# A change to a kernel

A Trainium2 kernel in raw Bass. Each change is traced through the code before it is run; then its result is given, and at the end why.

## The inputs

From the reference program:

~~~python
kernel_name = 'mk_flamingo_gated_d4_seqx_r8_0c566b'
~~~

The reference program's inputs, by name, type and shape:

~~~text
x: float32 [4, 512, 128]
ctx_1024: float32 [4, 32, 128]
mask_1x1xSxS2_ik0: int32 [1, 1, 512, 32]
g_xattn: float32 [4]
g_ffn: float32 [4]
L0_xattn_Wq: float32 [128, 128]
L0_xattn_bq: float32 [128]
L0_xattn_Aq: float32 [8, 128]
L0_xattn_Bq: float32 [128, 8]
L0_xattn_Wk: float32 [128, 128]
L0_xattn_bk: float32 [128]
L0_xattn_Ak: float32 [8, 128]
L0_xattn_Bk: float32 [128, 8]
L0_xattn_Wv: float32 [128, 128]
L0_xattn_bv: float32 [128]
L0_xattn_Av: float32 [8, 128]
L0_xattn_Bv: float32 [128, 8]
L0_xattn_Wo: float32 [128, 128]
L0_xattn_bo: float32 [128]
L0_xattn_Ao: float32 [8, 128]
L0_xattn_Bo: float32 [128, 8]
L0_ffn_gate_w: float32 [32, 128]
L0_ffn_gate_bias: float32 [32]
L0_ffn_expert_gate: float32 [32, 64, 128]
L0_ffn_expert_up: float32 [32, 64, 128]
L0_ffn_expert_down: float32 [32, 128, 64]
L0_ffn_shared_gate: float32 [128, 128]
L0_ffn_shared_up: float32 [128, 128]
L0_ffn_shared_down: float32 [128, 128]
L1_xattn_Wq: float32 [128, 128]
L1_xattn_bq: float32 [128]
L1_xattn_Wk: float32 [128, 128]
L1_xattn_bk: float32 [128]
L1_xattn_Wv: float32 [128, 128]
L1_xattn_bv: float32 [128]
L1_xattn_Wo: float32 [128, 128]
L1_xattn_bo: float32 [128]
L1_ffn_router_w: float32 [8, 128]
L1_ffn_w_fc: float32 [8, 128, 512]
L1_ffn_b_fc: float32 [8, 512]
L1_ffn_w_proj: float32 [8, 512, 128]
L1_ffn_b_proj: float32 [8, 128]
L2_xattn_weight: float32 [128, 128]
L2_xattn_kp_w: float32 [128, 128]
L2_xattn_kp_b: float32 [128]
L2_ffn_gate_w: bfloat16 [32, 128]
L2_ffn_bias: float32 [32]
L2_ffn_W1: bfloat16 [32, 128, 64]
L2_ffn_W3: bfloat16 [32, 128, 64]
L2_ffn_W2: bfloat16 [32, 64, 128]
L2_ffn_sw1: bfloat16 [64, 128]
L2_ffn_sw3: bfloat16 [64, 128]
L2_ffn_sw2: bfloat16 [128, 64]
L3_xattn_Wk: float32 [128, 128]
L3_xattn_Wv: float32 [128, 128]
L3_xattn_bv: float32 [128]
L3_xattn_Wq: float32 [128, 128]
L3_xattn_bq: float32 [128]
L3_xattn_Wo: float32 [128, 128]
L3_xattn_bo: float32 [128]
L3_ffn_router_w: float32 [128, 16]
L3_ffn_expert_bias: float32 [16]
L3_ffn_shared_w1: float32 [1, 128, 512]
L3_ffn_shared_w2: float32 [1, 128, 512]
L3_ffn_shared_w3: float32 [1, 512, 128]
L3_ffn_routed_w1: float32 [16, 128, 128]
L3_ffn_routed_w2: float32 [16, 128, 128]
L3_ffn_routed_w3: float32 [16, 128, 128]
~~~

## The kernel

This version passes the check below. Parts that the changes do not touch are left out, as marked.

~~~python
from contextlib import ExitStack
import concourse.bass as bass
import numpy as np
from concourse import mybir
F32 = mybir.dt.float32
F32R = mybir.dt.float32r
BF16 = mybir.dt.bfloat16
I32 = mybir.dt.int32
ALU = mybir.AluOpType
ACT = mybir.ActivationFunctionType
AX = mybir.AxisListType.X
B, S, D = 4, 512, 128
TB = S // 128
KEYS = 32
HEADS, DK = 16, 8
# ... lines 16 to 19 left out
N_EXP = [32, 8, 32, 16]
# ... lines 21 to 28 left out
C_ID, C_HEAD, C_TRI, C_SEL, C_SEL16, C_SEL8, C_DFT = 0, 128, 144, 272, 304, 320, 328
FWD_RE_E, FWD_IM_E, FWD_RE_O, FWD_IM_O, W_IM_E, W_RE_E2, INV_RE_E, INV_IM_E, INV_RE_O, INV_IM_O = 0, 2, 4, 6, 8, 9, 10, 12, 14, 16
N_DFT = 18
C_ALL = C_DFT + N_DFT * 128
# ... lines 33 to 61 left out
    def link(self, ins):
        self.n += 1
        ins.then_inc(self.sem, 1)
        self.eng.wait_ge(self.sem, self.n)
def build(nc, a, out, stages=8):
    with ExitStack() as ctx:
        def sb(name, shape, dt=F32):
            return ctx.enter_context(nc.sbuf_tensor(name, shape, dt))
        def sem(name):
            return ctx.enter_context(nc.semaphore(name))
        psum = ctx.enter_context(nc.psum_tensor("psum", [128, 8, 512], F32))
        bank = [psum[:, i, :] for i in range(8)]
        G, U, W, ACC, T = bank[0:2], bank[2:4], bank[4:6], bank[6], bank[7]
        const = sb("const", [128, C_ALL])
        ident = const[:, C_ID:C_ID + 128]
        headmask = const[:, C_HEAD:C_HEAD + HEADS]
# ... lines 78 to 81 left out
        ones_row = sb("ones_row", [1, 128])
# ... lines 83 to 87 left out
        xn = sb("xn", [128, B * TB, D])
        xt = sb("xt", [128, 2, S])
# ... lines 90 to 96 left out
        hb = sb("hb", [128, 4, 512])
# ... lines 98 to 100 left out
        wk = sb("wk", [128, 6, 512])
        g_all = sb("g_all", [128, 8])
        tg = sb("tg", [128, 8])
# ... lines 104 to 109 left out
        bcol = sb("bcol", [128, 9])
# ... lines 111 to 117 left out
        mask_add = sb("mask_add", [128, TB, KEYS], BF16)
        anykeep = sb("anykeep", [128, TB])
        stats = sb("stats", [128, TB, 6])
        mv = sb("mv", [128, TB, 2])
        veps = sb("veps", [128, TB])
        rstd = sb("rstd", [128, TB])
# ... lines 124 to 131 stand in the diff
        t8 = sb("t8", [128, TB, 8])
# ... lines 133 to 147 left out
        d_x = [sem(f"d_x{b}") for b in range(B)]
# ... lines 149 to 156 stand in the diff
        wk_flat = wk[:, :, :].rearrange("p a c -> p (a c)")
        KEYS0 = KEYS + S
        p0 = [wk_flat[:, 0:544], wk_flat[:, 544:1088]]
        pt0 = [wk_flat[:, 1088:1600], wk_flat[:, 1600:2112]]
# ... lines 161 to 166 stand in the diff
        ctx_nat = hb[:, 2, 0:128]
        kpw_nat = hb[:, 3, 0:128]
# ... lines 169 to 179 left out
        early = const[:, C_DFT:]
        v0c = early[0:KEYS, 0:512].rearrange("p (b d) -> p b d", b=B)
# ... lines 182 to 188 stand in the diff
            return t[:, :].rearrange("p (k c) -> p k c", k=4)
# ... lines 190 to 219 left out
        QN = {l: quads_nat(l) for l in (1, 2, 3)}
        QBASE = {1: NQ0, 2: NQ0 + len(QN[1]), 3: NQ0 + len(QN[1]) + len(QN[2])}
# ... lines 222 to 233 left out
        def quad(r):
# ... lines 235 to 238 left out
            layer = 1 if r < QBASE[2] else 2 if r < QBASE[3] else 3
# ... lines 240 to 245 stand in the diff
            return CB[l] + b * NC[l] + c
        def softmax_num(l, b):
            return b if l == 1 else 16 + b
# ... lines 249 to 254 stand in the diff
                return None
# ... lines 256 to 259 left out
        def _(sp):
# ... lines 261 to 267 stand in the diff
                sp.dma_start(x[:, TB * b:TB * b + TB, :], a["x"][b].rearrange("(k p) d -> p k d", p=128)).then_inc(d_x[b], 16)
            for r in range(NQ):
                if r == QBASE[2]:
                    sp.wait_ge(q["x_done"], min(12, 4 * stages))
# ... lines 272 to 274 left out
                dst = stage[:, r % 2, :]
# ... lines 276 to 280 left out
                if layer == 2:
                    dst = dst.bitcast(BF16)[:, 0:512]
                src = QL0[r][0] if layer == 0 else QN[layer][r - QBASE[layer]][0]
                if len(src.shape) == 3:
                    dst = dst.rearrange("p (c i) -> p c i", c=src.shape[1])
# ... lines 286 to 318 left out
        def _(pool):
# ... lines 320 to 336 left out
            def rsqrt(n):
                pool.wait_ge(q["veps_set"], n + 1)
                pool.tensor_tensor(rstd[:, :], veps[:, :], neghalf[:, :], ALU.pow).then_inc(q["rstd_set"], 1)
            def split_low(r):
# ... lines 341 to 343 left out
                    pool.sem_inc(q["stage_used"], 1)
                    return
                src = stage[:, r % 2, :].rearrange("p (c h) -> p c h", c=4)
                pool.tensor_tensor(wb_lo[:, slot:slot + 4, :], src, wb_hi[:, slot:slot + 4, :].bitcast(F32),
                                   ALU.subtract).then_inc(q["stage_used"], 1)
            def low(l, b, c):
                k = knum(l, b, c)
# ... lines 351 to 374 stand in the diff
                    pool.tensor_copy(wa_hi[:, 48:51, :], sw_t[:, :, :]).then_inc(q["shared2"], 1)
                for b in range(B):
                    for c in range(NC[l]):
# ... lines 378 to 383 stand in the diff
        @block.scalar
        def _(act):
            for dst, src in SMALL:
                act.dma_start(dst, src).then_inc(d_small, 16)
# ... lines 388 to 390 left out
            act.activation(rw_hi[:, :], rw[:, :], ACT.Copy).then_inc(q["prep_act"], 1)
            def weights0(r):
                act.wait_ge(q["l0w_ps"], r + 1)
                slot, n, _ = quad(r)
# ... lines 395 to 404 stand in the diff
                i = softmax_num(l, b)
# ... lines 406 to 427 stand in the diff
                act.activation(xt_hi[:, b % 2, :], T[:, :], ACT.Copy).then_inc(q["xhi_done"], 1)
            def pre_score(l, b):
                act.wait_ge(q["logits_ps"], fnum(l, b))
                E = N_EXP[l]
                src = T[:, 0:TB * E].rearrange("p (k e) -> p k e", k=TB)
                if l == 1:
                    act.wait_ge(q["rsm_sub"], b + 1)
                    act.activation(rt[:, :, 0:E], rt[:, :, 0:E], ACT.Exp).then_inc(q["score_done"], 1)
                else:
                    act.activation(rt[:, :, 0:E], src, ACT.Sigmoid).then_inc(q["score_done"], 1)
            def pre_comb(l, b):
                rows = 3 * N_EXP[l]
                act.wait_ge(q["combt_ps"], fnum(l, b))
                act.activation(comb_t[0:rows, b % 2, :], T[:, :].bitcast(BF16)[0:rows, 0:S], ACT.Copy).then_inc(q["combt_done"], 1)
            def unit(l, b, c):
# ... lines 443 to 446 left out
                if l == 1:
                    act.activation(hb[:, k % 4, :], bank[k % 4][:, :], ACT.Gelu_apprx_tanh,
                                   bias=bfc[:, c:c + 1]).then_inc(q["sg_done"], 1)
# ... lines 450 to 491 left out
            for s in range(stages):
                l = s // 2
                if s == 0:
# ... lines 495 to 498 left out
                    for i in range(16):
# ... lines 500 to 502 left out
                        if i < 12:
                            if i % 4 == 0:
                                xf(0, i // 4 + 1)
# ... lines 506 to 512 stand in the diff
                            softmax_exp(l, b)
                        if b >= 1:
                            prob_t(l, b - 1)
                        if b + 2 < B and b + 2 >= 2:
# ... lines 517 to 534 stand in the diff
                    for i in range(5):
                        act.wait_ge(q["w_ps"], i + 1)
                        act.activation(wk[:, i, :], bank[1 + i][:, :], ACT.Copy).then_inc(q["w_sb"], 1)
                    for i in range(2):
# ... lines 539 to 546 stand in the diff
                            unit(l, b, c)
# ... lines 548 to 553 left out
                            if b + 1 < B:
                                if c == XHI_AT:
                                    pre_x(l, b + 1)
                                if c == SCORE_AT:
# ... lines 558 to 563 stand in the diff
                    high(l, B - 1, NC[l] - 1)
                    out_t(l, B - 1)
        @block.tensor
        def _(pe):
            t_uses = [0]
# ... lines 569 to 572 left out
            def mm(o, l, r, start, stop):
                return pe.matmul(o, l, r, start=start, stop=stop, skip_group_check=True)
# ... lines 575 to 578 left out
            b0, b1, b2, b3, b4, b5 = [bank[i] for i in range(6)]
            for j, src in enumerate((wnat[:, 0, :], wnat[:, 1, :], ctx_nat, wnat[:, 3, :])):
                last = pe.transpose(b0[:, 128 * j:128 * j + 128], src, ident)
            last.then_inc(q["prep_ps"], 1)
# ... lines 583 to 590 stand in the diff
            last.then_inc(q["prep_ps"], 1)
            pe.transpose(b4[:, 0:32], rw_nat[0:32, 0, :], ident[0:32, 0:32])
# ... lines 593 to 625 left out
            for r in range(NQ0):
# ... lines 627 to 631 left out
                last.then_inc(q["l0w_ps"], 1)
            pe.wait_ge(q["l0w_lo"], NQ0)
            def xt_in(s, b):
# ... lines 635 to 641 stand in the diff
                n = KW[l]
# ... lines 643 to 660 left out
            def values(l, b):
# ... lines 662 to 664 left out
                if b >= 2:
                    pe.wait_ge(q["x_done"], 4 * (2 * l) + b - 1)
                v = v3
# ... lines 668 to 718 stand in the diff
                use_t()
                E, off = N_EXP[l], (0, 32, 40, 72)[l]
                for k in range(TB):
                    o = T[:, E * k:E * k + E]
                    hi, lo = (t[:, b % 2, 128 * k:128 * k + 128] for t in (xt_hi, xt_lo))
                    rh, rl = rw_hi[:, off:off + E], rw_lo[:, off:off + E]
                    mm(o, lo, rl, True, False)
                    mm(o, lo, rh, False, False)
                    mm(o, hi, rl, False, False)
                    last = mm(o, hi, rh, False, True)
                last.then_inc(q["logits_ps"], 1)
# ... lines 730 to 735 left out
            def comb_in(l, b):
                rows = 3 * N_EXP[l]
# ... lines 738 to 780 left out
            def down(l, b, c):
# ... lines 782 to 784 left out
                if c == 0:
                    if fnum(l, b) > 4 * l + 1:
                        pe.wait_ge(q["outt_done"], fnum(l, b) - 1)
                    if l == 1:
                        for j in range(3):
                            mm(ACC[:, :], bproj_bf[:, j, :], comb_t[0:24, b % 2, :], j == 0, False)
                pe.wait_ge(q["hlo_done"], k + 1)
                mm(ACC[:, :], wh[:, s, :], h_hi[:, k % 3, :], c == 0 and l != 1, False)
# ... lines 793 to 842 left out
            for s in range(stages):
                l = s // 2
                if s == 0:
# ... lines 846 to 849 left out
                    for i in range(16):
# ... lines 851 to 855 left out
                        if i < 12:
                            if i % 4 == 0:
                                xt_in(0, i // 4 + 1)
                            else:
# ... lines 860 to 868 stand in the diff
                            xt_in(s, b + 2)
                            xf_base[(s, b + 2)] = t_uses[0]
# ... lines 871 to 873 left out
                        if b >= 1:
# ... lines 875 to 889 stand in the diff
# ... lines 890 to 907 left out
                else:
                    def pre(b, part):
# ... lines 910 to 913 left out
                        elif part == 2 and l == 2:
# ... lines 915 to 921 stand in the diff
# ... lines 922 to 924 left out
                    for b in range(B):
                        for c in range(NC[l]):
# ... lines 927 to 932 left out
                            if b + 1 < B:
# ... lines 934 to 939 stand in the diff
# ... lines 940 to 944 left out
            dve.tensor_copy(w0t[:, 1, :], bank[0][:, 128:256]).then_inc(ps, 1)
            dve.tensor_copy(ctxt, bank[0][:, 256:384]).then_inc(ps, 1)
# ... lines 947 to 952 stand in the diff
            dve.tensor_copy(bfc[:, :], bank[4][:, 128:160]).then_inc(ps, 1)
            dve.tensor_copy(bcol[:, :], bank[4][:, 160:169]).then_inc(ps, 1)
# ... lines 955 to 961 left out
            dve.scalar_tensor_tensor(w0, cols4(bank[6]), 2.0, w0t, ALU.mult, ALU.add).then_inc(ps, 1)
# ... lines 963 to 968 stand in the diff
            dve.tensor_tensor(v0row, bank[7][0:1, 128:256], bo[:, 0, :], ALU.add).then_inc(ps, 1)
            dve.tensor_scalar(kt1[:, 0, :], bank[7][:, 256:384], bcol[:, 4:5], None, ALU.add).then_inc(ps, 1)
            dve.tensor_scalar(kt1[:, 1, :], bank[7][:, 384:512], bcol[:, 5:6], None, ALU.add).then_inc(ps, 1)
# ... lines 972 to 976 left out
            sc = D ** -0.5
# ... lines 978 to 999 left out
                dve.sem_inc(q["stage_used"], 1)
            def norm(s, b):
                moments(s, b)
                scale_rows(s, b)
            def moments(s, b):
                if 4 * s + b:
                    dve.wait_ge(q["ln_done"], 4 * s + b)
                if s == 0:
                    dve.wait_ge(d_x[b], 16)
                else:
                    dve.wait_ge(q["x_done"], 4 * (s - 1) + b + 1)
                for k in range(TB):
                    last = dve.bn_stats(stats[:, k, :], x[:, TB * b + k, :])
                link(last)
                for k in range(TB):
                    last = dve.bn_aggr(mv[:, k, :], stats[:, k, :])
                link(last)
# ... lines 1017 to 1053 stand in the diff
            def lo_x(l, b):
                dve.wait_ge(q["xhi_done"], fnum(l, b))
                dve.tensor_tensor(xt_lo[:, b % 2, :], T[:, :], xt_hi[:, b % 2, :].bitcast(F32), ALU.subtract).then_inc(q["xlo_done"], 1)
                dve.wait_ge(q["xlo_done"], fnum(l, b))
                dve.sem_inc(q["T_free"], 1)
# ... lines 1059 to 1070 left out
            def route_shift(l, b):
                if l == 1:
                    E = N_EXP[l]
                    s_ = rt[:, :, 0:E]
                    dve.wait_ge(q["logits_ps"], fnum(l, b))
                    src = T[:, 0:TB * E].rearrange("p (k e) -> p k e", k=TB)
                    link(dve.tensor_reduce(wsum[:, :], src, AX, ALU.max))
                    dve.tensor_tensor(s_, src, wsum[:, :].unsqueeze(2).broadcast_to([128, TB, E]), ALU.subtract).then_inc(q["rsm_sub"], 1)
            def route(l, b):
                for part in (route_scores, route_groups, route_top, route_weigh):
                    part(l, b)
            def route_scores(l, b):
                E = N_EXP[l]
                s_ = rt[:, :, 0:E]
                c_ = ch[:, :, 0:E]
                if fnum(l, b) > 1:
                    dve.wait_ge(q["comb_done"], fnum(l, b) - 1)
                if l == 1:
                    dve.wait_ge(q["score_done"], fnum(l, b))
                    dve.sem_inc(q["T_free"], 1)
                    link(dve.tensor_reduce(wsum[:, :], s_, AX, ALU.add))
                    link(dve.reciprocal(wrec[:, :], wsum[:, :]))
                    link(dve.tensor_tensor(c_, s_, wrec[:, :].unsqueeze(2).broadcast_to([128, TB, E]), ALU.mult))
                    s_ = c_
                else:
                    dve.wait_ge(q["score_done"], fnum(l, b))
                    dve.sem_inc(q["T_free"], 1)
                    off = {0: 0, 2: 32, 3: 64}[l]
                    link(dve.tensor_tensor(c_, s_, rb[:, off:off + E].unsqueeze(1).broadcast_to([128, TB, E]), ALU.add))
# ... lines 1100 to 1124 left out
            def route_top(l, b):
                top(ch, N_EXP[l], TOP_K[l], mr)
            def route_weigh(l, b):
                E = N_EXP[l]
# ... lines 1129 to 1150 left out
            def route_end(l, b):
                E = N_EXP[l]
                m_, w_ = selm[:, :, 0:E], wsel[:, :, 0:E]
                if l == 2:
                    dve.wait_ge(q["cum_ps"], b + 1)
                    cum = T[:, 0:128].rearrange("p (k e) -> p k e", k=TB)
                    link(dve.tensor_scalar(m_, cum, CAPACITY + 0.5, None, ALU.is_lt))
                    dve.sem_inc(q["T_free"], 1)
                    link(dve.tensor_tensor(w_, w_, m_, ALU.mult))
                for j in range(2):
                    link(dve.tensor_copy(chl[:, :, E * j:E * j + E], w_))
                    rest = w_ if j == 0 else chl[:, :, 2 * E:3 * E]
                    last = dve.tensor_tensor(rest, w_, chl[:, :, E * j:E * j + E], ALU.subtract)
                    if j == 0:
                        link(last)
                last.then_inc(q["comb_done"], 1)
            def combt_free(l, b):
                dve.wait_ge(q["combt_done"], fnum(l, b))
                dve.sem_inc(q["T_free"], 1)
# ... lines 1170 to 1175 left out
                    dve.tensor_tensor(h, h, W[(k // 4) % 2][:, :], ALU.mult).then_inc(q["h_done"], 1)
# ... lines 1177 to 1180 left out
                    dve.tensor_tensor(h, h, W[k % 2][:, :], ALU.mult).then_inc(q["h_done"], 1)
                else:
                    dve.tensor_tensor(h, h, U[k % 2][:, :], ALU.mult).then_inc(q["h_done"], 1)
# ... lines 1184 to 1187 left out
            def probs0_out(i):
# ... lines 1189 to 1191 left out
                dve.tensor_copy(pt0[i % 2], W[i % 2][:, :]).then_inc(q["z_pt"], 1)
            def update0(i):
# ... lines 1194 to 1201 stand in the diff
                    dve.wait_ge(q["z_up"], i + 1)
                    dve.sem_inc(q["x_done"], 1)
            dve.wait_ge(q["act"], 1)
            for s in range(stages):
                l = s // 2
                if s == 0:
# ... lines 1208 to 1210 left out
                    for i in range(16):
# ... lines 1212 to 1216 left out
                        if i % 4 == 2 and i < 8:
# ... lines 1218 to 1225 stand in the diff
                            norm(s, b + 2)
# ... lines 1227 to 1229 left out
                        if b >= 1:
                            dve.wait_ge(q["pv_ps"], softmax_num(l, b))
                            update(s, b - 1, W[(b - 1) % 2], tg[:, l:l + 1])
# ... lines 1233 to 1256 stand in the diff
                    dve.tensor_tensor(hv[:, 0], blk[:, :, 0, :], blk[:, :, 2, :], ALU.add)
                    dve.tensor_tensor(hv[:, 1], blk[:, :, 1, :], blk[:, :, 3, :], ALU.add)
                    dve.tensor_tensor(hv[:, 2], blk[:, :, 0, :], blk[:, :, 2, :], ALU.subtract)
                    dve.tensor_tensor(hv[:, 3], blk[:, :, 1, :], blk[:, :, 3, :], ALU.subtract).then_inc(q["fft_in"], 1)
# ... lines 1261 to 1281 left out
                    for k in range(4):
                        o = xt[:, k % 2, :].rearrange("p (b d) -> p b d", b=B)
# ... lines 1284 to 1294 stand in the diff
                            mult(l, b, c)
                            if c == ADD_AT and b >= 1:
                                dve.wait_ge(q["outt_ps"], fnum(l, b - 1))
                                update(s, b - 1, T, tg[:, 4 + l:5 + l])
                                dve.wait_ge(q["x_done"], 4 * s + b)
                                dve.sem_inc(q["T_free"], 1)
                            if b + 1 < B:
# ... lines 1302 to 1317 left out
                                if c == WEIGH_AT:
# ... lines 1319 to 1324 stand in the diff
                    dve.sem_inc(q["T_free"], 1)
# ... lines 1326 to 1351 left out
~~~

## The check

Each version is built for the chip and then run in the instruction-level simulator with its race detector on. The run must end, and the outputs must be finite and agree with the reference within bounds. A version can fail by a data race, a semaphore race, a deadlock, NaN or inf, wrong values, a read of memory that it has not written, or a refusal by the build. The simulator fills memory that was never written with NaN and refuses most reads of bytes that still belong to an earlier tile. The race detector takes semaphore waits and drains, with what follows from them, as order. Queue order serves between TensorE's matmuls and transposes, except in the row-tile case below; on another engine it does not order a compute instruction's write after an earlier compute instruction's read, whatever the distance. It also counts as data races, when nothing orders them, two engines on one PSUM bank and 32-partition quadrant, reads included; two matmuls from different row tiles of one tiling mode into one bank and quadrant; and two Pool instructions in which different Q7 cores both read or both write the same 16 partitions, the cores being counted from each operand's start partition. A wait on an engine's compute instruction covers its earlier compute instructions. Most reads of SBUF or PSUM bytes last written under another tensor's name are refused, padding included.

## Change 1, to the kernel above

~~~diff
--- before.py
+++ after.py
@@ -124,8 +124,9 @@
         mx = sb("mx", [128, 16])
         zsum = sb("zsum", [128, 16])
         bq0s = sb("bq0s", [128, 1])
+        bq1s = sb("bq1s", [128, 1])
         sm = sb("sm", [128, 16])
-        sm1 = sb("sm1", [128, 16])
+        sm1 = const[:, C_SEL:C_SEL + 32].rearrange("p (i h) -> p i h", i=2)
         rt = sb("rt", [128, TB, 32])
         ch = sb("ch", [128, TB, 38])
         mr = sb("mr", [128, TB, 38])
@@ -149,8 +150,8 @@
         d_stage = [sem(f"d_stage{i}") for i in range(2)]
         names = """pool_set sel_set prep_ps prep_sb prep_act veps_set rstd_set ln_done xt_ps xhi_done xlo_done
             xf_done logits_ps score_done cum_need cum_ps comb_done combt_ps combt_done T_free g_done u_done sg_done
-            h_done hhi_done hlo_done down_done outt_done outt_ps x_done dve act pool s_ps s_sub s_exp s_prob
-            p_ps p_sb pv_ps l0w_ps l0w_hi l0w_lo stage_used mexp_max kbd_done m1_ps m1_sb fft_in fft_ps w_ps w_sb
+            h_done hhi_done hlo_done down_done outt_done outt_ps x_done dve act pool s_ps s_sub s_exp s_prob s_rec
+            p_ps p_sb pv_ps l0w_ps l0w_hi l0w_lo stage_used mexp_max kbd_done q1_need vbd_done v1_ps q1_ps fft_in fft_ps w_ps w_sb
             prod_done whi_done shared2 z_proj z_s z_max z_exp z_tr z_pt z_pp z_pv z_up inv_ps o_sb dw_done dwt_ps dwt_sb bf_done sw_done rsm_sub rsm_exp""".split()
         q = {n: sem(n) for n in names}
         wnat = wk[:, 0:3, :].rearrange("p a (m d) -> p (a m) d", m=4)
@@ -161,6 +162,8 @@
         ptc0 = [wk_flat[0:KEYS, 2112:2240], wk_flat[0:KEYS, 2240:2368]]
         w0t = xt[:, 0, :].rearrange("p (m d) -> p m d", m=4)
         w1t = xt[:, 1, :].rearrange("p (m d) -> p m d", m=4)
+        kbd1, vbd1, q1t = hb[:, 0:2, :], xt[:, 1, :], hb[:, 2:4, :]
+        v1 = xn[:, 2 * TB:, :].rearrange("p (a k) d -> p a (k d)", a=2)
         w3t = wk[:, 5, 0:384].rearrange("p (m d) -> p m d", m=3)
         ctxt = hb[:, 0, 0:128]
         kv3 = hb[:, 1, 0:256].rearrange("p (m c) -> p m c", m=2)
@@ -182,7 +185,6 @@
         w0 = early[:, 1792:2304].rearrange("p (m d) -> p m d", m=4)
         ctx0 = early[:, 512:640]
         v0row = early[0:1, 640:768]
-        crow1 = early[0:1, 768:1280]
         wq1, wo1t = early[:, 1280:1408], early[:, 1408:1536]
         kt1 = early[:, 1536:1792].rearrange("p (m c) -> p m c", m=2)
         def cols4(t):
@@ -240,6 +242,8 @@
             return QN[layer][r - QBASE[layer]][1:] + (layer,)
         def tnum(s, b):
             return 4 * TRANSPOSED[s] + b + 1
+        def xn_rows(s, b):
+            return TB * (b if s == 4 else b % 2)
         def fnum(l, b):
             return 4 * l + b + 1
         def knum(l, b, c):
@@ -249,6 +253,7 @@
         KW = {3: KEYS}
         NORM_AT, OUT_AT, BACK_AT, ADD_AT, XN_AT, XHI_AT, XLO_AT, LOGITS_AT, SCORE_AT = 0, 1, 0, 2, 2, 4, 5, 4, 6
         ROUTE_AT, RUN_AT, WEIGH_AT, COMB_AT, COMBT_AT = 7, 10, 12, 11, 13
+        NORM2_AT, XN2_AT, NORM3_AT, XN3_AT = 4, 6, 9, 11
         AHEAD = 3
         def split_round(l, b, c):
             if l == 3 or c % 4 != 2 or c > 14:
@@ -261,7 +266,7 @@
             sp.dma_start(const[:, 0:C_DFT], a["consts"][:, 0:C_DFT]).then_inc(d_const, 16)
             sp.dma_start(ctx_nat, a["ctx_1024"].rearrange("b t d -> (b t) d")).then_inc(d_wnat, 16)
             for i, n in enumerate([f"L{l}_xattn_W{w}" for l in (0, 1, 3) for w in "qkvo"]):
-                dst = wq1[:, :] if n == "L1_xattn_Wq" else w0t[:, 2, :] if n == "L0_xattn_Wv" else wnat[:, i, :]
+                dst = w0t[:, 2, :] if n == "L0_xattn_Wv" else wnat[:, i, :]
                 sp.dma_start(dst, a[n]).then_inc(d_wnat, 16)
             sp.dma_start(kpw_nat, a["L2_xattn_kp_w"]).then_inc(d_wnat, 16)
             for b in range(B):
@@ -351,24 +356,47 @@
                 pool.wait_ge(q["hhi_done"], k + 1)
                 pool.tensor_tensor(h_lo[:, k % 3, :], hb[:, k % 4, :], h_hi[:, k % 3, :].bitcast(F32),
                                    ALU.subtract).then_inc(q["hlo_done"], 1)
+            def by_heads(dst, j, b):
+                src = kt1[:, j, KEYS * b:KEYS * b + KEYS].unsqueeze(1).broadcast_to([128, HEADS, KEYS])
+                hm = headmask.unsqueeze(2).broadcast_to([128, HEADS, KEYS])
+                return pool.tensor_tensor(dst.rearrange("p (h t) -> p h t", h=HEADS), src, hm, ALU.mult)
             def kbd(b):
+                if b >= 2:
+                    pool.wait_ge(q["s_ps"], 4 * (b - 1))
+                by_heads(kbd1[:, b % 2, :], 0, b).then_inc(q["kbd_done"], 1)
+            def vbd(b):
                 if b >= 1:
-                    pool.wait_ge(q["m1_ps"], 3 * b)
-                for j in range(2):
-                    src = kt1[:, j, KEYS * b:KEYS * b + KEYS].unsqueeze(1).broadcast_to([128, HEADS, KEYS])
-                    hm = headmask.unsqueeze(2).broadcast_to([128, HEADS, KEYS])
-                    pool.tensor_tensor(hb[:, j, :].rearrange("p (h t) -> p h t", h=HEADS), src, hm,
-                                       ALU.mult).then_inc(q["kbd_done"], 1)
+                    pool.wait_ge(q["v1_ps"], b)
+                by_heads(vbd1, 1, b).then_inc(q["vbd_done"], 1)
+            def prob1(i):
+                pool.wait_ge(q["s_rec"], i + 1)
+                p = wk[:, i % 4, :].rearrange("p (h t) -> p h t", h=HEADS)
+                pool.tensor_tensor(p, p, sm1[:, i % 2, :].unsqueeze(2).broadcast_to([128, HEADS, KEYS]),
+                                   ALU.mult).then_inc(q["s_prob"], 1)
             for s in range(stages):
                 l = s // 2
+                if s == 2:
+                    pool.wait_ge(q["x_done"], 8)
+                    kbd(0)
+                    vbd(0)
+                    for i in range(16):
+                        b, k = divmod(i, TB)
+                        if k == 1 and b + 2 < B:
+                            rsqrt(4 * s + b + 2)
+                        prob1(i)
+                        if k == 0 and b + 1 < B:
+                            kbd(b + 1)
+                        if k == 2 and b + 1 < B:
+                            vbd(b + 1)
+                        if i == 11:
+                            rsqrt(4 * s + 4)
+                    continue
                 if s % 2 == 0:
-                    for b in range(B):
+                    for b in range(0 if s == 0 else 3 if s == 4 else 2, B):
                         rsqrt(4 * s + b)
-                    if s == 2:
-                        for b in range(B):
-                            kbd(b)
                     continue
-                rsqrt(4 * s)
+                if s != 3:
+                    rsqrt(4 * s)
                 if s == 3:
                     pool.wait_ge(q["x_done"], 8)
                     pool.wait_ge(q["prep_sb"], 9)
@@ -378,6 +406,10 @@
                         low(l, b, c)
                         if b + 1 < B and c == NORM_AT:
                             rsqrt(4 * s + b + 1)
+                        if b + 1 == B and s + 1 < stages:
+                            for j, at in enumerate((NORM_AT, NORM2_AT, NORM3_AT)):
+                                if c == at and (j < 2 or s == 3):
+                                    rsqrt(4 * s + 4 + j)
                         r = split_round(l, b, c)
                         if r is not None:
                             split_low(r)
@@ -395,10 +427,10 @@
                 act.activation(wa_hi[:, slot:slot + n, :], cols4(W[r % 2])[:, 0:n, :], ACT.Copy).then_inc(q["l0w_hi"], 1)
             def xf(s, b):
                 act.wait_ge(q["xt_ps"], tnum(s, b))
-                act.activation(xt[:, b % 2, :], T[:, :], ACT.Copy).then_inc(q["T_free"], 1)
+                act.activation(xt[:, 0 if s == 2 else b % 2, :], T[:, :], ACT.Copy).then_inc(q["T_free"], 1)
             def softmax_exp(l, b):
                 i = softmax_num(l, b)
-                n = KW[l] * TB if l in KW else 512
+                n = KW[l] * TB
                 act.wait_ge(q["s_sub"], i + 1)
                 act.activation(wk[:, 2 + b % 2, 0:n], wk[:, b % 2, 0:n], ACT.Exp).then_inc(q["s_exp"], 1)
             def prob_t(l, b):
@@ -406,22 +438,25 @@
                 act.wait_ge(q["p_ps"], i + 1)
                 if i >= 2:
                     act.wait_ge(q["pv_ps"], i - 1)
-                rows = KW[l] if l in KW else 128
-                src = U[b % 2] if l in KW else W[b % 2]
-                act.activation(wk[0:rows, 4 + b % 2, :], src[0:rows, :], ACT.Copy).then_inc(q["p_sb"], 1)
-            def m1(b):
-                sc = DK ** -0.5
-                act.wait_ge(q["m1_ps"], 3 * b + 1)
-                if b >= 1:
-                    act.wait_ge(q["s_ps"], 4 * b)
-                act.activation(hb[:, 2, :], T[:, :], ACT.Copy, scale=sc).then_inc(q["m1_sb"], 1)
-                act.wait_ge(q["m1_ps"], 3 * b + 2)
-                act.activation(crow1[:, :], T[0:1, :], ACT.Copy, scale=sc).then_inc(q["m1_sb"], 1)
-            def v1(b):
-                act.wait_ge(q["m1_ps"], 3 * b + 3)
-                if b >= 1:
-                    act.wait_ge(q["pv_ps"], 4 * b)
-                act.activation(hb[:, 3, :], T[:, :], ACT.Copy).then_inc(q["m1_sb"], 1)
+                act.activation(wk[0:KEYS, 4 + b % 2, :], U[b % 2][0:KEYS, :], ACT.Copy).then_inc(q["p_sb"], 1)
+            def exp1(i):
+                act.wait_ge(q["s_sub"], i + 1)
+                act.activation(wk[:, i % 4, :], wk[:, i % 4, :], ACT.Exp).then_inc(q["s_exp"], 1)
+            def prob_t1(i):
+                act.wait_ge(q["p_ps"], i + 1)
+                if i >= 2:
+                    act.wait_ge(q["pv_ps"], i - 1)
+                act.activation(wk[:, 4 + i % 2, :], W[i % 2][:, :], ACT.Copy).then_inc(q["p_sb"], 1)
+            def query1(b):
+                act.wait_ge(q["q1_ps"], b + 1)
+                if b >= 2:
+                    act.wait_ge(q["s_ps"], 4 * (b - 1))
+                act.activation(q1t[:, b % 2, :], T[:, :], ACT.Identity, bias=bq1s[:, 0:1], scale=DK ** -0.5).then_inc(q["T_free"], 1)
+            def value1(b):
+                act.wait_ge(q["v1_ps"], b + 1)
+                if b >= 2:
+                    act.wait_ge(q["pv_ps"], 4 * (b - 1))
+                act.activation(v1[:, b % 2, :], T[:, :], ACT.Copy).then_inc(q["T_free"], 1)
             def pre_x(l, b):
                 s = 2 * l + 1
                 act.wait_ge(q["xt_ps"], tnum(s, b))
@@ -506,7 +541,6 @@
                             else:
                                 project_out(i // 4 + 1, i % 4 - 1)
                 elif s % 2 == 0 and l in KW:
-                    xf(s, 0)
                     xf(s, 1)
                     for b in range(B + 1):
                         if b < B:
@@ -517,18 +551,26 @@
                             act.wait_ge(q["s_ps"], softmax_num(l, b) + 1)
                             xf(s, b + 2)
                 elif s == 2:
-                    for i in range(4 * B + 2):
-                        if i % 4 == 0 and i < 16:
-                            m1(i // 4)
-                            if i >= 8:
-                                act.wait_ge(q["s_ps"], i - 4)
-                            xf(s, i // 4)
-                        if i < 16:
-                            softmax_exp(1, i)
-                        if 1 <= i <= 16:
-                            prob_t(1, i - 1)
-                        if i % 4 == 0 and i < 16:
-                            v1(i // 4)
+                    query1(0)
+                    value1(0)
+                    exp1(0)
+                    for i in range(16):
+                        b, k = divmod(i, TB)
+                        if i + 1 < 16:
+                            exp1(i + 1)
+                        prob_t1(i)
+                        if b + 1 < B:
+                            if k == 0:
+                                xf(s, b + 1)
+                            if k == 1:
+                                query1(b + 1)
+                            if k == 3:
+                                value1(b + 1)
+                        if stages > 3:
+                            if i == 12:
+                                pre_x(1, 0)
+                            if i == 14:
+                                pre_score(1, 0)
                 elif s == 4:
                     act.wait_ge(q["dwt_ps"], 1)
                     act.activation(xt[:, 1, :], bank[0][:, :], ACT.Copy).then_inc(q["dwt_sb"], 1)
@@ -539,8 +581,9 @@
                         act.wait_ge(q["inv_ps"], i + 1)
                         act.activation(xt[:, i, :], bank[6 + i][:, :], ACT.Copy, scale=tg[:, 2:3]).then_inc(q["o_sb"], 1)
                 else:
-                    pre_x(l, 0)
-                    pre_score(l, 0)
+                    if l != 1:
+                        pre_x(l, 0)
+                        pre_score(l, 0)
                     pre_comb(l, 0)
                     for b in range(B):
                         for c in range(NC[l]):
@@ -558,6 +601,8 @@
                                     pre_score(l, b + 1)
                                 if c == COMBT_AT:
                                     pre_comb(l, b + 1)
+                            elif s in (1, 5) and s + 1 < stages and c == XHI_AT:
+                                xf(s + 1, 0)
                             r = split_round(l, b, c)
                             if r is not None:
                                 split_high(r)
@@ -583,8 +628,8 @@
             for j, src in enumerate((wnat[:, 5, :], wnat[:, 6, :], wnat[:, 7, :], kpw_nat)):
                 last = pe.transpose(b1[:, 128 * j:128 * j + 128], src, ident)
             last.then_inc(q["prep_ps"], 1)
-            for j in range(3):
-                last = pe.transpose(b2[:, 128 * j:128 * j + 128], wnat[:, 9 + j, :], ident)
+            for j, m in enumerate((9, 10, 11, 4)):
+                last = pe.transpose(b2[:, 128 * j:128 * j + 128], wnat[:, m, :], ident)
             last.then_inc(q["prep_ps"], 1)
             for j in range(4):
                 last = pe.transpose(b3[0:R, 128 * j:128 * j + 128], lora_b[:, j, :], ident)
@@ -635,7 +680,7 @@
                 pe.wait_ge(q["ln_done"], 4 * s + b + 1)
                 use_t()
                 for k in range(TB):
-                    last = pe.transpose(T[:, 128 * k:128 * k + 128], xn[:, TB * b + k, :], ident)
+                    last = pe.transpose(T[:, 128 * k:128 * k + 128], xn[:, xn_rows(s, b) + k, :], ident)
                 last.then_inc(q["xt_ps"], 1)
             xf_base = {}
             def scores(l, b):
@@ -668,51 +713,47 @@
                 for k in range(TB):
                     last = mm(W[b % 2][:, 128 * k:128 * k + 128], wk[0:n, 4 + b % 2, 128 * k:128 * k + 128], v[:, b, :], True, True)
                 last.then_inc(q["pv_ps"], 1)
-            def m1(b):
-                pe.wait_ge(q["kbd_done"], 2 * b + 2)
+            def query1(b):
                 use_t()
-                mm(T[:, :], wq1[:, :], hb[:, 0, :], True, True).then_inc(q["m1_ps"], 1)
-                pe.wait_ge(q["m1_sb"], 3 * b + 1)
-                mm(T[0:1, :], bcol[:, 3:4], hb[:, 0, :], True, True).then_inc(q["m1_ps"], 1)
-                pe.wait_ge(q["m1_sb"], 3 * b + 2)
-                t_uses[0] -= 1
-            def v1(b):
+                mm(T[:, :], wq1[:, :], xt[:, 0, :], True, True).then_inc(q["q1_ps"], 1)
+                q1_base[b] = t_uses[0]
+            def value1(b):
+                pe.wait_ge(q["vbd_done"], b + 1)
                 use_t()
                 for j in range(4):
-                    last = mm(T[:, 128 * j:128 * j + 128], hb[:, 1, 128 * j:128 * j + 128], wo1t[:, :], True, True)
-                last.then_inc(q["m1_ps"], 1)
-                pe.wait_ge(q["m1_sb"], 3 * b + 3)
-                t_uses[0] -= 1
+                    last = mm(T[:, 128 * j:128 * j + 128], vbd1[:, 128 * j:128 * j + 128], wo1t[:, :], True, True)
+                last.then_inc(q["v1_ps"], 1)
+                v1_base[b] = t_uses[0]
+            q1_base, v1_base = {}, {}
             def scores1(i):
                 b, k = divmod(i, TB)
                 if k == 0:
-                    m1(b)
-                    xt_in(2, b)
-                    xf_base[(2, b)] = t_uses[0]
-                    pe.wait_ge(q["T_free"], xf_base[(2, b)])
+                    pe.wait_ge(q["T_free"], q1_base[b])
+                    pe.wait_ge(q["kbd_done"], b + 1)
                 o = bank[i % 4]
                 if i >= 4:
                     pe.wait_ge(q["s_sub"], i - 3)
-                mm(o[:, :], ones_row[:, :], crow1[:, :], True, False)
                 mm(o[:, :].rearrange("p (h t) -> p h t", h=HEADS), ident_bf[:, :],
-                   mask_add[:, k, :].unsqueeze(1).broadcast_to([128, HEADS, KEYS]), False, False)
-                mm(o[:, :], xt[:, b % 2, 128 * k:128 * k + 128], hb[:, 2, :], False, True).then_inc(q["s_ps"], 1)
+                   mask_add[:, k, :].unsqueeze(1).broadcast_to([128, HEADS, KEYS]), True, False)
+                mm(o[:, :], q1t[:, b % 2, 128 * k:128 * k + 128], kbd1[:, b % 2, :], False, True).then_inc(q["s_ps"], 1)
             def probs_t1(i):
                 pe.wait_ge(q["s_prob"], i + 1)
                 if i >= 2:
                     pe.wait_ge(q["p_sb"], i - 1)
                 for j in range(4):
-                    last = pe.transpose(W[i % 2][:, 128 * j:128 * j + 128], wk[:, 2 + i % 2, 128 * j:128 * j + 128], ident)
+                    last = pe.transpose(W[i % 2][:, 128 * j:128 * j + 128], wk[:, i % 4, 128 * j:128 * j + 128], ident)
                 last.then_inc(q["p_ps"], 1)
             def values1(i):
                 b, k = divmod(i, TB)
                 pe.wait_ge(q["p_sb"], i + 1)
+                if k == 0:
+                    pe.wait_ge(q["T_free"], v1_base[b])
                 if k == 0 and b >= 1:
                     pe.wait_ge(q["x_done"], 8 + b)
                 o = ACC[:, 128 * k:128 * k + 128]
                 mm(o, ones_row[:, :], bo[:, 1, :], True, False)
                 for j in range(4):
-                    last = mm(o, wk[:, 4 + i % 2, 128 * j:128 * j + 128], hb[:, 3, 128 * j:128 * j + 128], False, j == 3)
+                    last = mm(o, wk[:, 4 + i % 2, 128 * j:128 * j + 128], v1[:, b % 2, 128 * j:128 * j + 128], False, j == 3)
                 last.then_inc(q["pv_ps"], 1)
             def logits(l, b):
                 pe.wait_ge(q["xlo_done"], fnum(l, b))
@@ -860,9 +901,8 @@
                                 project(i // 4 + 1, i % 4 - 1)
                     values0(15)
                 elif s % 2 == 0 and l in KW:
-                    for b in range(2):
-                        xt_in(s, b)
-                        xf_base[(s, b)] = t_uses[0]
+                    xt_in(s, 1)
+                    xf_base[(s, 1)] = t_uses[0]
                     scores(l, 0)
                     for b in range(B):
                         if b + 2 < B:
@@ -875,15 +915,29 @@
                             values(l, b - 1)
                     values(l, B - 1)
                 elif s == 2:
+                    query1(0)
+                    value1(0)
                     scores1(0)
+                    scores1(1)
                     for i in range(16):
-                        if i + 1 < 16:
-                            scores1(i + 1)
+                        b, k = divmod(i, TB)
+                        if i + 2 < 16:
+                            scores1(i + 2)
                         probs_t1(i)
                         if i >= 1:
                             values1(i - 1)
-                        if i % 4 == 0:
-                            v1(i // 4)
+                        if b + 1 < B:
+                            if k == 0:
+                                xt_in(2, b + 1)
+                            if k == 1:
+                                query1(b + 1)
+                            if k == 3:
+                                value1(b + 1)
+                        if stages > 3:
+                            if i == 12:
+                                xt_in(3, 0)
+                            if i == 13:
+                                logits(1, 0)
                     values1(15)
                 elif s == 4:
                     pe.wait_ge(q["dw_done"], 1)
@@ -915,7 +969,7 @@
                             running(b)
                         elif part == 3:
                             comb_in(l, b)
-                    for p in range(4):
+                    for p in range(3 if l == 1 else 0, 4):
                         pre(0, p)
                     pe.wait_ge(q["stage_used"], NQ if l == 3 else QBASE[l + 1])
                     if l == 2:
@@ -934,6 +988,9 @@
                                 for at, p in ((XN_AT, 0), (LOGITS_AT, 1), (RUN_AT, 2), (COMB_AT, 3)):
                                     if c == at:
                                         pre(b + 1, p)
+                            elif s in (1, 5) and s + 1 < stages and c == XN_AT:
+                                xt_in(s + 1, 0)
+                                xf_base[(s + 1, 0)] = t_uses[0]
                     out_back(l, B - 1)
         @block.vector
         def _(dve):
@@ -947,6 +1004,7 @@
             dve.wait_ge(q["prep_ps"], 4)
             dve.tensor_copy(w1t, cols4(bank[1])).then_inc(ps, 1)
             dve.tensor_copy(lora_bt[:, :, :], cols4(bank[3])[0:R]).then_inc(ps, 1)
+            dve.tensor_copy(wq1[:, :], bank[2][:, 384:512])
             dve.tensor_copy(w3t, cols4(bank[2])[:, 0:3, :]).then_inc(ps, 1)
             dve.wait_ge(q["prep_ps"], 6)
             dve.tensor_copy(rw[:, 0:72], bank[4][:, 0:72]).then_inc(ps, 1)
@@ -963,6 +1021,7 @@
             dve.wait_ge(ps, 10)
             dve.tensor_copy(wo1t[:, :], w1t[:, 2, :])
             dve.tensor_copy(ctx0, ctxt).then_inc(ps, 1)
+            dve.tensor_scalar(bq1s[:, :], bcol[:, 3:4], DK ** -0.5, None, ALU.mult)
             dve.tensor_scalar(bq0s[:, :], bcol[:, 0:1], D ** -0.5, None, ALU.mult).then_inc(ps, 1)
             dve.wait_ge(q["prep_ps"], 8)
             dve.tensor_copy(w0[:, 2, :], bank[7][:, 0:128]).then_inc(ps, 1)
@@ -1017,37 +1076,49 @@
                 dve.tensor_scalar(veps[:, :], mv[:, :, 1], EPS, None, ALU.add).then_inc(q["veps_set"], 1)
             def scale_rows(s, b):
                 dve.wait_ge(q["rstd_set"], 4 * s + b + 1)
+                before = (s, b - 2) if s != 4 and b >= 2 else (s - 1, b + 2) if b < 2 else None
+                if before and before[0] >= 0 and before[0] != 4:
+                    dve.wait_ge(q["xt_ps"], tnum(*before))
                 for k in range(TB):
-                    last = dve.tensor_scalar(xn[:, TB * b + k, :], x[:, TB * b + k, :], mv[:, k, 0:1], rstd[:, k:k + 1],
+                    last = dve.tensor_scalar(xn[:, xn_rows(s, b) + k, :], x[:, TB * b + k, :], mv[:, k, 0:1], rstd[:, k:k + 1],
                                              ALU.subtract, ALU.mult)
                 last.then_inc(q["ln_done"], 1)
             def shift(l, b):
                 i = softmax_num(l, b)
-                if l in KW:
-                    g, n, src = TB, KW[l], G[b % 2]
-                else:
-                    g, n, src = HEADS, KEYS, bank[b % 4]
+                dve.wait_ge(q["s_ps"], i + 1)
+                dve.wait_ge(q["s_sub"], i)
+                if b >= 2:
+                    dve.wait_ge(q["s_exp"], i - 1)
+                src = G[b % 2][:, 0:TB * KEYS].rearrange("p (g n) -> p g n", g=TB)
+                link(dve.tensor_reduce(mx[:, 0:TB], src, AX, ALU.max))
+                dve.tensor_tensor(wk[:, b % 2, 0:TB * KEYS].rearrange("p (g n) -> p g n", g=TB), src,
+                                  mx[:, 0:TB].unsqueeze(2).broadcast_to([128, TB, KEYS]), ALU.subtract).then_inc(q["s_sub"], 1)
+            def normalise(l, b):
+                i = softmax_num(l, b)
+                p = wk[:, 2 + b % 2, 0:TB * KEYS].rearrange("p (g n) -> p g n", g=TB)
+                dve.wait_ge(q["s_exp"], i + 1)
+                dve.wait_ge(q["s_prob"], i)
+                link(dve.tensor_reduce(sm[:, 0:TB], p, AX, ALU.add))
+                link(dve.reciprocal(sm1[:, 0, 0:TB], sm[:, 0:TB]))
+                dve.tensor_tensor(p, p, sm1[:, 0, 0:TB].unsqueeze(2).broadcast_to([128, TB, KEYS]), ALU.mult).then_inc(q["s_prob"], 1)
+            def shift1(i):
                 dve.wait_ge(q["s_ps"], i + 1)
                 if i >= 1:
                     dve.wait_ge(q["s_sub"], i)
+                if i >= 4:
+                    dve.wait_ge(q["p_ps"], i - 3)
+                src = bank[i % 4][:, :].rearrange("p (h t) -> p h t", h=HEADS)
+                link(dve.tensor_reduce(mx[:, :], src, AX, ALU.max))
+                dve.tensor_tensor(wk[:, i % 4, :].rearrange("p (h t) -> p h t", h=HEADS), src,
+                                  mx[:, :].unsqueeze(2).broadcast_to([128, HEADS, KEYS]), ALU.subtract).then_inc(q["s_sub"], 1)
+            def sums1(i):
+                dve.wait_ge(q["s_exp"], i + 1)
+                link(dve.tensor_reduce(sm[:, :], wk[:, i % 4, :].rearrange("p (h t) -> p h t", h=HEADS), AX, ALU.add))
+                link(dve.reciprocal(sm[:, :], sm[:, :]))
                 if i >= 2:
-                    dve.wait_ge(q["s_exp"], i - 1)
-                src = src[:, 0:g * n].rearrange("p (g n) -> p g n", g=g)
-                link(dve.tensor_reduce(mx[:, 0:g], src, AX, ALU.max))
-                dve.tensor_tensor(wk[:, b % 2, 0:g * n].rearrange("p (g n) -> p g n", g=g), src,
-                                  mx[:, 0:g].unsqueeze(2).broadcast_to([128, g, n]), ALU.subtract).then_inc(q["s_sub"], 1)
-            def normalise(l, b):
-                i = softmax_num(l, b)
-                g, n = (TB, KW[l]) if l in KW else (HEADS, KEYS)
-                p = wk[:, 2 + b % 2, 0:g * n].rearrange("p (g n) -> p g n", g=g)
-                dve.wait_ge(q["s_exp"], i + 1)
-                if i >= 1:
-                    dve.wait_ge(q["s_prob"], i)
-                link(dve.tensor_reduce(sm[:, 0:g], p, AX, ALU.add))
-                link(dve.reciprocal(sm1[:, 0:g], sm[:, 0:g]))
-                if l == 1:
-                    link(dve.tensor_scalar(sm1[:, :], sm1[:, :], anykeep[:, b % TB:b % TB + 1], None, ALU.mult))
-                dve.tensor_tensor(p, p, sm1[:, 0:g].unsqueeze(2).broadcast_to([128, g, n]), ALU.mult).then_inc(q["s_prob"], 1)
+                    dve.wait_ge(q["s_prob"], i - 1)
+                dve.tensor_scalar(sm1[:, i % 2, :], sm[:, :], anykeep[:, i % TB:i % TB + 1], None, ALU.mult).then_inc(q["s_rec"], 1)
+                dve.wait_ge(q["s_rec"], i + 1)
             def update(s, b, src, scale):
                 dve.scalar_tensor_tensor(x[:, TB * b:TB * b + TB, :], cols4(src), scale, x[:, TB * b:TB * b + TB, :],
                                          ALU.mult, ALU.add).then_inc(q["x_done"], 1)
@@ -1194,8 +1265,8 @@
                 dve.wait_ge(q["z_pv"], i + 1)
                 if i:
                     dve.wait_ge(q["z_up"], i)
-                link(dve.reciprocal(sm1[:, 0:1], zsum[:, i:i + 1]))
-                link(dve.tensor_scalar(sm[:, 0:1], sm1[:, 0:1], tg[:, 0:1], None, ALU.mult))
+                link(dve.reciprocal(sm1[:, 0, 0:1], zsum[:, i:i + 1]))
+                link(dve.tensor_scalar(sm[:, 0:1], sm1[:, 0, 0:1], tg[:, 0:1], None, ALU.mult))
                 dve.scalar_tensor_tensor(x[:, i, :], ACC[:, 0:128], sm[:, 0:1], x[:, i, :],
                                          ALU.mult, ALU.add).then_inc(q["z_up"], 1)
                 if i % TB == TB - 1:
@@ -1218,8 +1289,6 @@
                             norm(0, i // 4 + 2)
                     update0(15)
                 elif s % 2 == 0 and l in KW:
-                    norm(s, 0)
-                    norm(s, 1)
                     shift(l, 0)
                     for b in range(B):
                         if b + 2 < B:
@@ -1233,24 +1302,40 @@
                     dve.wait_ge(q["pv_ps"], softmax_num(l, B - 1) + 1)
                     update(s, B - 1, W[(B - 1) % 2], tg[:, l:l + 1])
                 elif s == 2:
-                    for b in range(B):
-                        norm(s, b)
-                    shift(1, 0)
+                    shift1(0)
                     for i in range(16):
+                        b, k = divmod(i, TB)
                         if i + 1 < 16:
-                            shift(1, i + 1)
-                        normalise(1, i)
-                        if i % 4 == 1 and i > 4:
-                            dve.wait_ge(q["pv_ps"], i - 1)
-                            update(s, i // 4 - 1, ACC, tg[:, 1:2])
+                            shift1(i + 1)
+                        if k == 1 and b >= 1:
+                            dve.wait_ge(q["pv_ps"], 4 * b)
+                            update(s, b - 1, ACC, tg[:, 1:2])
+                        if k == 1 and b + 2 < B:
+                            moments(s, b + 2)
+                        if k == 2 and b + 2 < B:
+                            scale_rows(s, b + 2)
+                        if stages > 3 and i == 13:
+                            lo_x(1, 0)
+                        sums1(i)
+                        if stages > 3:
+                            if i == 10:
+                                moments(3, 0)
+                            if i == 11:
+                                scale_rows(3, 0)
+                            if i == 14:
+                                route_shift(1, 0)
+                                route_scores(1, 0)
+                            if i == 15:
+                                route_top(1, 0)
+                                route_weigh(1, 0)
+                                route_end(1, 0)
                     dve.wait_ge(q["pv_ps"], 16)
                     update(s, 3, ACC, tg[:, 1:2])
                 elif s == 4:
                     for b in range(B):
                         dve.tensor_scalar(xt[:, 0, 128 * b:128 * b + 128], w2conv[:, :], kmod[:, b:b + 1], None, ALU.mult) if b < B - 1 else \
                             dve.tensor_scalar(xt[:, 0, 128 * b:128 * b + 128], w2conv[:, :], kmod[:, b:b + 1], None, ALU.mult).then_inc(q["dw_done"], 1)
-                    for b in range(B):
-                        norm(s, b)
+                    norm(s, 3)
                     dve.wait_ge(q["ln_done"], 4 * s + B)
                     blk = xn[:, :, :].rearrange("p (b k) d -> p b k d", b=B)
                     hv = hb[:, :, :].rearrange("p m (b d) -> p m b d", b=B)
@@ -1284,11 +1369,11 @@
                         dve.tensor_tensor(xv[:, :, k, :], xv[:, :, k, :], o, ALU.add if k < 2 else ALU.subtract).then_inc(q["x_done"], 1)
                     dve.wait_ge(q["x_done"], 20)
                 else:
-                    norm(s, 0)
-                    lo_x(l, 0)
-                    route_shift(l, 0)
-                    route(l, 0)
-                    route_end(l, 0)
+                    if l != 1:
+                        norm(s, 0)
+                        lo_x(l, 0)
+                        route(l, 0)
+                        route_end(l, 0)
                     combt_free(l, 0)
                     for b in range(B):
                         for c in range(NC[l]):
@@ -1319,6 +1404,13 @@
                                     route_end(l, b + 1)
                                 if c == COMBT_AT:
                                     combt_free(l, b + 1)
+                            elif s + 1 < stages:
+                                for j, (at, xn_at) in enumerate(((NORM_AT, XN_AT), (NORM2_AT, XN2_AT), (NORM3_AT, XN3_AT))):
+                                    if j < 2 or s == 3:
+                                        if c == at:
+                                            moments(s + 1, j)
+                                        if c == xn_at:
+                                            scale_rows(s + 1, j)
                     dve.wait_ge(q["outt_ps"], fnum(l, B - 1))
                     update(s, B - 1, T, tg[:, 4 + l:5 + l])
                     dve.wait_ge(q["x_done"], 4 * s + B)
~~~

### Trace

**1. Inventory of the diff, in order.**
- `bq1s` is added. `sm1` moves to `const` columns 272..303, as [128,2,16].
- Semaphores: `s_rec`, `q1_need`, `vbd_done`, `v1_ps`, `q1_ps` in; `m1_ps`, `m1_sb` out.
- `kbd1` = hb 0..1, `q1t` = hb 2..3, `vbd1` = xt 1, `v1` = xn rows 8..15. `crow1` is gone.
- `xn_rows` folds xn to rows 0..7, except at s == 4. New constants NORM2_AT to XN3_AT.
- SP: L1 Wq goes to wnat slot 4.
- Pool: `by_heads`, `kbd`, `vbd`, `prob1`, and a new rsqrt schedule.
- ACT: `exp1`, `prob_t1`, `query1`, `value1`; xf(s+1,0) moves into stages 1 and 5; pre_x and pre_score of layer 1 move into stage 2.
- PE: a fourth transpose into b2; query1, value1, scores1 two ahead; xt_in(3,0) and logits(1,0) in stage 2.
- DVE: wq1 copy, bq1s, scale_rows waits, shift, normalise, shift1, sums1; norms and the whole first route of layer 1 move earlier.

**2. Wq1.** Names count q,k,v,o for layers 0,1,3, so L1 Wq is i = 4. PE transposes it to bank 2 columns 384..511, under prep_ps 3. DVE has waited prep_ps 4, and w3t uses columns 0..383. `mm(T, wq1, xt[:,0,:])` gives W·xᵀ, the query transposed. `scale=DK ** -0.5` with bq1s = bq·scale is the scaled biased query, so the dropped constant row is replaced. The values agree.

**3. rsqrt count against veps.** Stage 0 calls 0..3. Stage 1 calls 4..7, then 8 and 9 at b=3, c=0 and 4. Stage 2 calls 10 (i=1), 11 (i=5), 12 (i=11). Stage 3 calls 13..15, then 16, 17, 18. Stage 4 calls 19. Stage 5 calls 20..23, then 24, 25. Stage 6 calls 26, 27. DVE's moments follow the same sequence, and each scale_rows comes two chunks after its moments. No number is skipped or doubled.

**4. xn folding.** (2,0) rewrites rows 0..3 after xt_ps of (1,2). (2,2) waits for (2,0), transposed in stage 1. (3,0) at i=11 waits for (2,2), transposed at PE i=4. (4,2) writes rows 8..11, last read as v1 by values1, and DVE passed `wait_ge(q["pv_ps"], 16)`. All are ordered.

**5. Stage 2 operands.** kbd(0) and vbd(0) follow x_done 8, so hb, xt 1 and banks 0..3 are quiet; scores1(0) waits kbd_done 1. q1t slot reuse: ACT query1(2) waits s_ps 4, query1(3) waits 8. kbd(2) waits 4. v1 reuse: value1(2) waits pv_ps 4. vbd(1) waits v1_ps 1. xt 0 is rewritten by xf(2,1) after xt_ps, which PE issues after query1(0).

**6. wk ring.** shift1(4) overwrites slot 0 after p_ps 1. exp1 is in place, sums1 reads after s_exp, and Pool multiplies after s_rec. sm1[i%2] is rewritten after s_prob i-1. sm is rewritten only after s_rec i. Pool's operands all start at partition 0, so each core keeps its own partitions.

**7. Can stage 2 deadlock?** At i=5, DVE's update(2,0) needs pv_ps 4, given by values1(3) at PE i=4. values1(4) at PE i=5 needs x_done 9. scores1(8) at PE i=6 needs query1(2), issued at PE i=5. At i=13, DVE does update(2,2) (pv_ps 12, from PE i=12), then lo_x, which needs pre_x at ACT i=12; PE logits waits xlo_done 5. At i=14, pre_score needs rsm_sub 1 from DVE i=14, after sums1(14). Every wait has its supplier ahead of it.

**8. const columns for sm1.** Is the selection matrix still read? The lines that read C_SEL are left out. `sel_set` suggests a Pool copy made early, and DVE waits for rstd_set later in Pool's order. This stays open but likely harmless.

**9. What did the moved norm(3,0) order?** Before the change, DVE ran `update(s, 3, ACC, tg[:, 1:2])` and then norm(3,0). PE's xt_in(3,0) waited ln_done 13, so every PE instruction of stage 3 followed DVE's read of ACC (bank 6). Now scale_rows(3,0) runs at i=11, and lo_x, route and route_end all run before the update. comb_done 5 is also incremented before it.

PE after values1(15): `for p in range(3 if l == 1 else 0, 4)` leaves only comb_in(1,0). It needs comb_done 5 and a T_free that route_scores supplied at i=14. Next comes stage_used up to QBASE[2], supplied by weight splitting of earlier layers. The up matmuls write banks 0..3, free since s_sub 16.

Then down(1,0,0): `if fnum(l, b) > 4 * l + 1` is 5 > 5, false, so there is no outt_done wait. With l == 1 it issues `mm(ACC[:, :], bproj_bf[:, j, :], comb_t[0:24, b % 2, :], j == 0, False)` before `pe.wait_ge(q["hlo_done"], k + 1)`.

**10. Does anything else order that write after the update?** hlo_done k+1 would, since mult on DVE follows the update, but it is awaited only after the three bproj matmuls. combt_done comes from ACT, whose pre_comb hangs on combt_ps only. combt_free's T_free increment follows the update, but PE's next use of T is xt_in(3,1) at c == XN_AT = 2, after down of c=0 if the loop downs chunk c at trip c. Pool's stage 3 opens with x_done 8, not 12. No printed PE wait asks for x_done 12. Lines 782 to 784 of down and 927 to 932 of the loop are left out; a wait there could close this.

DVE's read of bank 6 needs only pv_ps 16, so the update and the bproj write lie on two unordered branches over the same 128 partitions. The Trainium skill's PSUM page says that a TensorE write and a VectorE access to one bank and quadrant collide without arbitration.

**11. Same question for other layers.** Layers 0, 2 and 3 keep norm(s,0) after the preceding update, under `if l != 1`, so ln_done still orders them. Stage 2's values1(0) into ACC follows vbd_done, hence x_done 8. Only stage 3 lost its guard.

**12. Weighing.** Arithmetic, counts, slots and progress all hold. The unguarded place is ACC between update(2,3) and the first bproj matmul of stage 3, whose ordering came from the ln_done chain that the change moved ahead. The forecast is a data race on PSUM bank 6, uncertain by the unseen lines of down and the loop.

Verdict before the run: it fails with a data race (chance of passing: 36 in 100).

### Result

The version failed with a data race.

~~~text
PsumBankConflict: PSUM bank conflict (core 0): PE WRITE(psum) and the earlier DVE READ(psum) both use PSUM bank 6, partitions 0-31, and nothing orders them: the earlier instruction is DVE instruction #722 and engine PE is only synchronized with DVE instructions through #721.
Prior Instruction I-10455 : DVE TensorScalarPtr wait:S[pv_ps]>=16 out=[dt.float32@x_set+1536:[[2048, 128], [1, 512]]] in=[dt.float32@psum_set+3072:[[4096, 128], [1, 512]], dt.float32@tg_set+1:[[8, 128], [1, 1]], dt.float32@x_set+1536:[[2048, 128], [1, 512]]] op0=AluOpType.mult reverse0=False op1=AluOpType.add reverse1=False apply_transpose=False is_tensor_scalar_addr=False is_scalar_tensor_tensor=True is_tensor_tensor_scan=False negate_second_output=False  update:S[x_done]++1
Current Instruction I-5632 :  PE Matmult out=[dt.float32@psum_set+3072:[[4096, 128], [1, 512]]] in=[dt.bfloat16@comb_t_set:[[1024, 24], [1, 512]], dt.bfloat16@bproj_bf_set:[[384, 24], [1, 128]]] start_tensor_calc=True stop_tensor_calc=False tile_size=(32, 128) tile_position=(0, 0) 
~~~

## Trying a fix

Steps 9 and 10 found this fault. DVE instruction #722 is `update(s, 3, ACC, tg[:, 1:2])`, waiting `pv_ps` 16; the PE write to bank 6 is the first `bproj_bf` matmul. PE needs `x_done` 12 before it, once, at batch 0.

~~~diff
--- before.py
+++ after.py
@@ -828,4 +828,6 @@
                         pe.wait_ge(q["outt_done"], fnum(l, b) - 1)
                     if l == 1:
+                        if b == 0:
+                            pe.wait_ge(q["x_done"], 12)
                         for j in range(3):
                             mm(ACC[:, :], bproj_bf[:, j, :], comb_t[0:24, b % 2, :], j == 0, False)
~~~

The twelfth `x_done` increment is that of `update(2, 3)`, so the wait orders its read of ACC before the write. That update needs only `pv_ps` 16 from `values1(15)`, already issued by PE, so no cycle arises. Increment 13 follows `outt_ps` and is therefore ordered after the wait. No space is added. The remaining risk is a second fault hidden in later stages, such as the reused `C_SEL` columns. Chance of passing: 80 in 100.

The patched version passed the check.

The run confirms that `x_done` 12 orders the read of `ACC` before the `bproj_bf` write; the patched version was not run on a chip. It cures the fault and keeps the whole change. It gives up only the overlap of the three batch 0 bproj matmuls with `update(2, 3)`, as `hlo_done` follows that update anyway. The same wait after `values1(15)` in stage 2 would also serve, but holds back more PE work.

## Why change 1 failed

A bank passed from DVE's read to PE's write needs PE to wait, directly or through other engines, for something that comes after the read; `pv_ps` orders only the other direction. Before the change, `ln_done` of `norm(3, 0)`, run after the update, gave that order. A chip is exposed too: the PSUM page says that TensorE and VectorE on one bank and quadrant at once raise `PSUM_COLLISION` and spoil reads. Neither version was run on a chip, so an actual overlap was not observed.

The trace in hindsight. The forecast before the first run was right, and by the true cause. Step 9 decided it: the moved norm had ordered PE behind the update, and "5 > 5, false" leaves `down` without a wait. Step 10 adds that `hlo_done` comes after the bproj matmuls. Both numbers, 5 and 12, recount correctly.

One statement in step 3 is false: "each scale_rows comes two chunks after its moments". That holds for the norms moved into stages 1, 3 and 5, but in stage 2 `scale_rows` comes one round after `moments` (k == 1 and k == 2, or i == 10 and i == 11), and `norm` calls the two back to back. The rsqrt count does not depend on it.

The result settles the doubt of step 10 about the left-out lines of `down` and of the loop: none held a closing wait. Step 8, on the reuse of the selection columns for `sm1`, rested on left-out lines; the patched version keeps that reuse, so it is settled for the check.

To carry over. When a block is moved ahead of another access on its engine, as the norm and route here were moved ahead of an update, list each access of another engine to the same memory that had been ordered behind that access only through the moved block's semaphore. Then look for a first-trip case, such as `fnum(l, b) > 4 * l + 1`, that skips the wait for the reused bank.
